# A change to a kernel

A Trainium2 kernel in raw Bass. Each change is traced through the code before it is run; then its result is given, and at the end why.

## The inputs

From the reference program:

~~~python
kernel_name = 'mk_seq_preln_d2_jaxref_r8_5f078e'
~~~

The reference program's inputs, by name, type and shape:

~~~text
L0_attn_x: float32 [4, 1024, 128]
L0_attn_Wq: float32 [1024, 128]
L0_attn_Wk: float32 [1024, 128]
L0_attn_Wv: float32 [1024, 128]
L0_attn_Wo: float32 [128, 1024]
L0_ffn_gate_w: float32 [8, 128]
L0_ffn_gate_b: float32 [8]
L0_ffn_expert_bias: float32 [8]
L0_ffn_w1: float32 [8, 128, 512]
L0_ffn_b1: float32 [8, 512]
L0_ffn_w2: float32 [8, 512, 128]
L0_ffn_b2: float32 [8, 128]
L1_attn_wq: float32 [128, 128]
L1_attn_w_down: float32 [128, 64]
L1_attn_wk_up: float32 [64, 128]
L1_attn_wv_up: float32 [64, 128]
L1_attn_wo: float32 [128, 128]
L1_ffn_gate_w: float32 [8, 128]
L1_ffn_w1: float32 [8, 128, 352]
L1_ffn_w2: float32 [8, 352, 128]
L1_ffn_w3: float32 [8, 128, 352]
L1_ffn_sw1: float32 [128, 192]
L1_ffn_sw2: float32 [192, 128]
L1_ffn_sw3: float32 [128, 192]
~~~

## The kernel

This version passes the check below. Parts that the changes do not touch are left out, as marked.

~~~python
from contextlib import ExitStack
import concourse.bass as bass
from concourse import mybir
ACT = mybir.ActivationFunctionType
ALU = mybir.AluOpType
AX_X = mybir.AxisListType.X
F32 = mybir.dt.float32
F32R = mybir.dt.float32r
BF16 = mybir.dt.bfloat16
I32 = mybir.dt.int32
U32 = mybir.dt.uint32
P = 128
D = 128
BATCH, SEQ = 4, 1024
TILES = SEQ // P
TOKENS = BATCH * SEQ
ALL_TILES = TOKENS // P
HALF = 512
LN_EPS = 1e-5
def ge(eng, sem, value):
    if isinstance(value, int) and value <= 0:
        return
    eng.wait_ge(sem, value)
def of(dram, index):
    if isinstance(index, int):
        return dram[index]
    names = "abcde"[:len(dram.shape) - 1]
    rest = " ".join(names[1:])
    return dram[bass.ds(index, 1)].rearrange(f"z {' '.join(names)} -> (z {names[0]}) {rest}")
class Kit:
    def __init__(self, nc, ctx, passed):
        self.nc, self.ctx, self.passed = nc, ctx, passed
    def scope(self, ctx):
        return Kit(self.nc, ctx, self.passed)
    def sb(self, name, shape, dt=F32):
        return self.ctx.enter_context(self.nc.sbuf_tensor(name, shape, dt))
    def ps(self, name, shape, dt=F32):
        return self.ctx.enter_context(self.nc.psum_tensor(name, shape, dt))
    def ge_apart(self, eng, sem, value):
# ... lines 40 to 176 stand in the diff
        for j in range(TILES):
            lead = max(0, j * P - half * HALF)
            if lead >= HALF:
                continue
            chunks.append((half, j, HALF - lead, at))
            at += 2 * (HALF - lead)
    return chunks, at
CHUNKS, P_COLS = chunk_plan()
# ... lines 185 to 191 stand in the diff
    DH = P // 2
    SEQ_BITS = PAIRS.bit_length() - 1
    with ExitStack() as ctx:
        k = kit.scope(ctx)
        xt = k.sb("a0_xt", [P, SEQ])
        xh = k.sb("a0_xh", [P, 2 * SEQ], F32R)
        xl = k.sb("a0_xl", [P, 2 * SEQ], F32R)
# ... lines 199 to 203 left out
        stage = k.sb("a0_stage", [P, 2, 2, SEQ], F32R)
        q_st = [k.sb(f"a0_q{i}", [P, 2, SEQ], F32R) for i in range(2)]
        kh_st = [k.sb(f"a0_kh{i}", [P, 2, SEQ], F32R) for i in range(2)]
        kl_st = [k.sb(f"a0_kl{i}", [P, 2, SEQ], F32R) for i in range(2)]
# ... lines 208 to 213 stand in the diff
        ot = k.sb("a0_ot", [P, SEQ])
# ... lines 215 to 220 stand in the diff
        wv_loaded = [sem(f"a0_wv_loaded{i}") for i in range(2)]
        wo_loaded = [sem(f"a0_wo_loaded{i}") for i in range(2)]
        w_high, w_split = sem("a0_w_high"), sem("a0_w_split")
        NAMES = ["k0", "k1", "q0", "q1", "v0", "v1"]
        proj = {n: sem(f"a0_proj_{n}") for n in NAMES}
        evac = {n: sem(f"a0_evac_{n}") for n in NAMES}
        high = {n: sem(f"a0_high_{n}") for n in NAMES[:4]}
        stacked = sem("a0_stacked")
        scored, tanh_done, exp_done, masked = (sem(f"a0_{n}") for n in ("scored", "tanh", "exp", "masked"))
        pv_done = [sem(f"a0_pv{i}") for i in range(2)]
        added = sem("a0_added")
        summed, recip, r_high, r_split = (sem(f"a0_{n}") for n in ("summed", "recip", "r_high", "r_split"))
# ... lines 233 to 241 left out
        xflat = x[:].rearrange("p t d -> p (t d)")
        def exists(u):
            return not isinstance(u, int) or 0 <= u < UNITS
        def chunk_of(buffer, i, cols=None):
            _, _, width, at = CHUNKS[i]
            a, b = cols or (0, width)
            return buffer[:, at:at + 2 * width].rearrange("p (h q) -> p h q", h=2)[:, :, a:b]
        def load_unit(sp, n, p):
            if not exists(n):
                return
            kit.ge_apart(sp, w_split, n - 1)
            sp.dma_start(w[p][:], of(w_dram, n & (PAIRS - 1))[:, 0:2, :]).then_inc(w_loaded[p], 16)
# ... lines 254 to 259 stand in the diff
            src = of(xt_dram, ((n >> SEQ_BITS) + 1) & (BATCH - 1))
            to = ((n + TILES) & (2 * TILES - 1)) * P
            for part_, x_ in ((1, xh), (2, xl)):
                sp.dma_start(x_[:, bass.ds(to, P)].bitcast(F32), src[part_][:, bass.ds(tile * P, P)])\
                    .then_inc(x_loaded, 16)
# ... lines 265 to 274 stand in the diff
                sp.dma_start(wo[p][:], of(w_dram, u & (PAIRS - 1))[:, 3, :]).then_inc(wo_loaded[p], 16)
            n, pn = u + 1, 1 - p
            if exists(n):
                kit.ge_apart(sp, proj["v1"], n - 1)
                sp.dma_start(wv[pn][:], of(w_dram, n & (PAIRS - 1))[:, 2, :]).then_inc(wv_loaded[pn], 16)
                sg = stage[:].bitcast(F32)
                A, B = slice(0, DH), slice(DH, P)
                for what, first, second in (("k", "k0", "k1"), ("q", "q0", "q1")):
                    kit.ge_apart(sp, evac[first], n + 1)
                    kit.ge_apart(sp, evac[second], n + 1)
                    if what == "q":
# ... lines 286 to 292 left out
                    for st, to, h, frm, hl in moves:
                        sp.dma_start(st[to, h, :].bitcast(F32), sg[frm, row, hl, :]).then_inc(stacked, 16)
            load_xt(sp, u + 1)
        def split_w(pool, n, p):
# ... lines 297 to 302 left out
            nc.gpsimd.tensor_tensor(wl[p][:], w[p][:, 0:2, :], wh[p][:].bitcast(F32),
                                    ALU.subtract).then_inc(w_split, 1)
        def pool_step(pool, u, p):
            for g in DIAGONAL_GROUPS:
                if exists(u):
                    kit.ge_apart(pool, exp_done, u * len(GROUPS) + g + 1)
                    for i in range(*GROUPS[g]):
                        blk = chunk_of(prob[p], i, (0, P))
                        last = nc.gpsimd.affine_select(out=blk, in_=blk, compare_op=ALU.is_ge, fill=0.0, base=0,
                                                       pattern=[[0, 2], [1, P]], channel_multiplier=-1)
                    last.then_inc(masked, 1)
                if g == 0:
                    split_w(pool, u + 2, p)
        def act_high(act, n, name):
# ... lines 317 to 322 left out
            nc.scalar.copy(stage[:, which, 0, half * HALF:(half + 1) * HALF], misc[:, half, :])\
                .then_inc(high[name], 1)
        def act_v(act, u, p, half):
# ... lines 326 to 328 left out
            nc.scalar.copy(v[p][:, half * (TILES // 2):(half + 1) * (TILES // 2), :].rearrange("p t d -> p (t d)"),
                           misc[:, half, :]).then_inc(evac[f"v{half}"], 1)
        def act_out(act, m, half):
            if not exists(m):
                return
            act.wait_ge(pv_done[half], m + 1)
            ge(act, wo_done[half], m)
# ... lines 336 to 341 stand in the diff
            g = 0
            for i in range(0, NCH, 2):
                both = (i, i + 1)
                for c in both:
                    if exists(u):
                        width = CHUNKS[c][2]
                        act.wait_ge(scored, u * NCH + c + 1)
                        nc.scalar.activation(chunk_of(prob[p], c), score_ps[:, c % 2, :, 0:width], ACT.Tanh,
                                             scale=scale / clamp).then_inc(tanh_done, 1)
# ... lines 351 to 357 left out
                if i + 2 == GROUPS[g][1]:
                    if exists(u):
                        a, (_, _, width, at) = CHUNKS[GROUPS[g][0]][3], CHUNKS[i + 1]
                        act.wait_ge(tanh_done, u * NCH + i + 2)
                        nc.scalar.activation(prob[p][:, a:at + 2 * width], prob[p][:, a:at + 2 * width], ACT.Exp,
                                             scale=clamp).then_inc(exp_done, 1)
                    g += 1
        def pe_scores(pe, u, p, i):
# ... lines 366 to 370 left out
            for h in range(2):
                for st in (kh_st, kl_st):
                    last = nc.tensor.matmul(score_ps[:, i % 2, h, 0:width], st[p][:, h, j * P:(j + 1) * P],
                                            q_st[p][:, h, q0:q0 + width], start=st is kh_st, stop=st is kl_st)
            last.then_inc(scored, 1)
        def pe_pv(pe, m, p, i):
            half, j, width, _ = CHUNKS[i]
            g = [g for g, (a, b) in enumerate(GROUPS) if a == i]
            if g and g[0] in DIAGONAL_GROUPS:
                pe.wait_ge(masked, m * 2 + DIAGONAL_GROUPS.index(g[0]) + 1)
            elif g:
                pe.wait_ge(exp_done, m * len(GROUPS) + g[0] + 1)
# ... lines 383 to 388 stand in the diff
                                      v[p][:, j, h * DH:(h + 1) * DH], chunk_of(prob[p], i)[:, h, :],
                                      start=j == 0, stop=j == last_j)
            if j == last_j:
                mm.then_inc(pv_done[half], 1)
        def pe_qk(pe, n, p, name):
# ... lines 394 to 399 stand in the diff
               {"q0": n + 1, "q1": n + 1, "k1": n - 2}.get(name, 0))
            cols = bass.ds(((n >> SEQ_BITS) & 1) * SEQ + half * HALF, HALF)
            terms = [(wh, xh), (wh, xl), (wl, xh)]
            for t, (ws, xs) in enumerate(terms):
                mm = nc.tensor.matmul(misc[:, half, :], ws[p][:, which, :], xs[:, cols],
                                      start=t == 0, stop=t == len(terms) - 1)
            mm.then_inc(proj[name], 1)
        def pe_v(pe, n, p, half):
            if exists(n + 1):
                pe.wait_ge(evac[f"q{half}"], n + 2)
# ... lines 410 to 416 stand in the diff
                mm = nc.tensor.matmul(misc[:, half, t * P:(t + 1) * P], xt[:, tile * P:(tile + 1) * P],
                                      wv[p][:], start=True, stop=True)
            mm.then_inc(proj[f"v{half}"], 1)
        def pe_sum(pe, m):
# ... lines 421 to 425 left out
            for half in range(2):
                for h in range(2):
                    row = 32 * (2 * half + h)
                    mm = nc.tensor.matmul(misc[row:row + 32, 0, :], ones[:, 0:32],
# ... lines 430 to 452 left out
        def pe_step(pe, u, p):
# ... lines 454 to 475 left out
        def dve_split(dve, n, name):
            which, half = "qk".index(name[0]), int(name[1])
            cols = slice(half * HALF, (half + 1) * HALF)
            dve.wait_ge(high[name], n + 1)
            nc.vector.tensor_tensor(stage[:, which, 1, cols], misc[:, half, :],
                                    stage[:, which, 0, cols].bitcast(F32), ALU.subtract).then_inc(evac[name], 1)
        def dve_adds(dve, m, p, g):
# ... lines 483 to 498 left out
            done = {0: 0, 1: 4, 2: 5, 3: 7}[g]
            for s, (kind, cols, a, b) in enumerate(steps):
                if kind == "acc":
                    dve.wait_ge(added, m * ADDS + done + s)
# ... lines 503 to 507 left out
        def dve_recip(dve, m):
            dve.wait_ge(summed, m + 1)
            ge(dve, bcast[1], m)
            nc.vector.reciprocal(rsum[:], misc[:, 0, :]).then_inc(recip, 1)
# ... lines 512 to 524 left out
        def dve_x_add(dve, m, half):
            dve.wait_ge(wo_done[half], m + 1)
            ge(dve, x_added[half], m)
            at = ((m >> SEQ_BITS) & (BATCH - 1)) * SEQ + half * HALF
            rows = xflat[:, bass.ds(at, HALF)]
            nc.vector.tensor_tensor(rows, rows, misc[:, half, :], ALU.add).then_inc(x_added[half], 1)
        def dve_step(dve, u, p):
# ... lines 532 to 536 left out
            for what, m, arg in order:
                if not exists(m):
                    continue
                if what == "norm":
                    dve_norm(dve, m, arg)
                elif what == "split":
                    dve_split(dve, m, arg)
                elif what == "x":
                    dve_x_add(dve, m, arg)
                elif what == "adds":
                    dve_adds(dve, m, p if m is u else 1 - p, arg)
                elif what == "recip":
                    dve_recip(dve, m)
                elif what == "r_high":
# ... lines 551 to 558 stand in the diff
                for par in range(2):
                    step(eng, it * 2 + (4 + par), par)
            for u in range(4 + 2 * looped, UNITS + 2):
                step(eng, u, u % 2)
# ... lines 563 to 585 stand in the diff
                    for h in range(2):
# ... lines 587 to 593 stand in the diff
QUADS = HEADS1 // QUAD
PARTS = 3
V_COLS, OUT_ROWS = 16, 32
class Projected:
    BUFS = 3
    ROWS = PARTS * PARTS * DH1
    def __init__(self, nc, kit):
        self.nc, self.kit = nc, kit
        self.part = [[kit.sb(f"p1_part{i}{par}", [P, PARTS, SEQ], BF16) for par in range(2)] for i in range(2)]
        self.values = [kit.sb(f"p1_values{par}", [P, QUADS, TILES, QUAD, V_COLS]) for par in range(2)]
        self.q_st = [kit.sb(f"a1_q{i}", [P, QUAD, SEQ], BF16) for i in range(self.BUFS)]
        self.k_st = [kit.sb(f"a1_k{i}", [P, QUAD, SEQ], BF16) for i in range(self.BUFS)]
        self.v_st = [kit.sb(f"a1_v{i}", [P, TILES, QUAD, V_COLS]) for i in range(self.BUFS)]
        self.identb = kit.sb("a1_identb", [P, P], BF16)
        self.page_mask = kit.sb("a1_page_mask", [P, P], BF16)
        self.ones_rows = kit.sb("a1_ones_rows", [PARTS, QUAD, SEQ], BF16)
        self.stored = [nc.alloc_semaphore(name=f"p1_stored{b}") for b in range(BATCH)]
        self.st_loaded = [nc.alloc_semaphore(name=f"a1_st_loaded{i}") for i in range(self.BUFS)]
# ... lines 612 to 615 left out
    def load_rows(self, sp, parts_dram, v_dram, n, b3):
        batch, quad = (n >> 2) & (BATCH - 1), n & (QUADS - 1)
        src = of(parts_dram, batch)
        for which, st in ((0, self.q_st), (1, self.k_st)):
            for a in range(PARTS):
                row0 = a * (PARTS * DH1)
                for b in range(PARTS):
                    part = a if which == 0 else b
                    rows = src[which * PARTS + part].rearrange("(g h d) t -> g d h t", g=QUADS, h=QUAD)
                    sp.dma_start(st[b3][row0 + b * DH1:row0 + (b + 1) * DH1, :, :], of(rows, quad))\
                        .then_inc(self.st_loaded[b3], 16)
        sp.dma_start(self.v_st[b3][:], of(of(v_dram, batch), quad)).then_inc(self.st_loaded[b3], 16)
def norm_project1(nc, kit, sem, x, ident, eps, wq_dram, wdown_dram, wk_dram, wv_dram, rope_dram, parts_dram, v_dram, kept):
    with ExitStack() as ctx:
        k = kit.scope(ctx)
        L = wdown_dram.shape[1]
# ... lines 632 to 636 left out
        stats = [k.sb(f"p1_stats{i}", [P, TILES, 6]) for i in range(2)]
        mv = [k.sb(f"p1_mv{i}", [P, TILES, 2]) for i in range(2)]
        std = [k.sb(f"p1_std{i}", [P, TILES]) for i in range(2)]
        rstd = [k.sb(f"p1_rstd{i}", [P, TILES]) for i in range(2)]
        xn = [k.sb(f"p1_xn{i}", [P, TILES, D]) for i in range(2)]
        xt = [k.sb(f"p1_xt{i}", [P, SEQ]) for i in range(2)]
# ... lines 643 to 645 left out
        turned = k.ps("p1_turned", [P, SEQ])
# ... lines 647 to 649 left out
        part, values = kept.part, kept.values
        rest = [k.sb(f"p1_rest{i}", [P, SEQ]) for i in range(2)]
        w_loaded, rope_loaded, v_set, masks_made = (sem(f"p1_{n}") for n in ("w_loaded", "rope_loaded", "v_set", "masks_made"))
        cleared, ones_made, ones_loaded = (sem(f"p1_{n}") for n in ("cleared", "ones_made", "ones_loaded"))
        stats_done, mv_done, std_done, rstd_done, xn_done = (sem(f"p1_{n}") for n in ("stats", "mv", "std", "rstd", "xn"))
        turn_done, xt_done, lat_done, lat_out, v_done, v_out = \
            (sem(f"p1_{n}") for n in ("turn", "xt", "lat", "lat_out", "v", "v_out"))
        projected, cos_done, sin_done, rot_done = (sem(f"p1_{n}") for n in ("projected", "cos", "sin", "rot"))
        hi_done, rest_done, mid_done, lo_done = (sem(f"p1_{n}") for n in ("hi", "rest", "mid", "lo"))
# ... lines 659 to 661 left out
        with nc.Block() as block:
            @block.sync
            def _(sp):
                for dst, frm in ((wd[:, 0, :], wdown_dram), (wd[:, 1, :], wdown_dram), (wq[:], wq_dram),
                                 (wk[0:L, :], wk_dram[:, 0, :]), (wk[L:P, :], wk_dram[:, 1, :]),
                                 (wv[0:L, :], wv_dram), (wv[L:P, :], wv_dram)):
                    sp.dma_start(dst, frm).then_inc(w_loaded, 16)
# ... lines 669 to 856 left out
def attention1(nc, kit, sem, ident, parts_dram, v_dram, kept, out, scale):
# ... lines 858 to 861 left out
    RING = 6
# ... lines 863 to 873 left out
        prob = [k.sb(f"a1_p{i}", [P, 2, HALF]) for i in range(RING)]
# ... lines 875 to 878 left out
        ot = k.sb("a1_ot", [P, 2, HALF])
        rs = k.sb("a1_rs", [P, TILES // 2, QUAD])
        score_ps = k.ps("a1_score", [P, 2, 2, HALF])
        out_ps = k.ps("a1_out", [P, HALF])
# ... lines 883 to 925 left out
        def load_unit(sp, n, b3, d3):
            if not exists(n):
                return
            kit.ge_apart(sp, pv_chunks, (n - BUFS + 1) * NCH)
            kept.load_rows(sp, parts_dram, v_dram, n, b3)
# ... lines 931 to 1095 left out
        def steps(eng, step):
            def plain(u):
                step(eng, u, u % BUFS, lambda k: (u + k) // BUFS)
            for u in (-1, 0):
                plain(u)
            looped = (UNITS - BUFS) // BUFS
            with eng.Fori(0, looped) as it:
                for i in range(BUFS):
                    step(eng, it * BUFS + (1 + i), (1 + i) % BUFS, lambda k, i=i: it + (1 + i + k) // BUFS)
            for u in range(1 + looped * BUFS, UNITS + 1):
                plain(u)
        with nc.Block() as block:
            @block.sync
            def _(sp):
                for b in range(1, BATCH):
                    sp.wait_ge(kept.stored[b], 16 * kept.STORES)
                steps(sp, sp_step)
            @block.gpsimd
            def _(pool):
                steps(pool, pool_step)
            @block.scalar
            def _(act):
                steps(act, act_step)
            @block.tensor
            def _(pe):
                steps(pe, pe_step)
            @block.vector
            def _(dve):
                nc.vector.memset(out_ps[:], 0.0).then_inc(out_cleared, 1)
                dve.sem_inc(rs_done, 1)
                steps(dve, dve_step)
# ... lines 1127 to 1131 left out
    def __init__(self, nc, kit, sem, tag, x, xt_all, w1_dram, w3_dram, w2_dram):
        self.nc = nc
        self.ROWS, self.NC = w2_dram.shape[:2]
        FF = w1_dram.shape[1]
        self.x, self.xt_all = x, xt_all
        self.w1, self.w3 = kit.sb(f"{tag}_w1", [P, FF]), kit.sb(f"{tag}_w3", [P, FF])
        self.w2 = kit.sb(f"{tag}_w2", [self.ROWS, self.NC, D])
        self.loads = [(self.w1, w1_dram), (self.w3, w3_dram), (self.w2, w2_dram)]
        self.silu = [kit.sb(f"{tag}_silu{i}", [self.ROWS, self.NC, HALF]) for i in range(2)]
        self.ht = [kit.sb(f"{tag}_ht{i}", [self.ROWS, self.NC, HALF]) for i in range(2)]
        self.h_ps = kit.ps(f"{tag}_h", [P, self.NC, HALF])
        self.g_ps = kit.ps(f"{tag}_g", [P, self.NC, HALF])
        self.y_ps = kit.ps(f"{tag}_y", [P, HALF])
        self.loaded = sem(f"{tag}_loaded")
        self.h_done, self.ht_done, self.silu_done, self.y_done, self.added = \
            (sem(f"{tag}_{n}") for n in ("h", "ht", "silu", "y", "added"))
# ... lines 1148 to 1181 left out
        rows = self.x[:].rearrange("p t d -> p (t d)")[:, n * HALF:(n + 1) * HALF]
        self.nc.vector.tensor_tensor(rows, rows, self.y_ps[:], ALU.add).then_inc(self.added, 1)
def dispatch(nc, kit, sem, tag, x, ident, eps, gate_dram, bias_dram, starts_dram, numbers_dram, choices, x_rows, w_loads,
             weights, tile_expert, tile_source, xt_all, shared, heads, wo_dram):
    E = gate_dram.shape[1]
# ... lines 1187 to 1196 left out
        bias = k.sb(f"{tag}_bias", [P, max(biases, 1), E])
# ... lines 1198 to 1200 left out
        stats = [k.sb(f"{tag}_stats{i}", [P, TILES, 6]) for i in range(2)]
        mv = [k.sb(f"{tag}_mv{i}", [P, TILES, 2]) for i in range(2)]
        std = [k.sb(f"{tag}_std{i}", [P, TILES]) for i in range(2)]
        rstd = [k.sb(f"{tag}_rstd{i}", [P, TILES]) for i in range(2)]
        xn = [[k.sb(f"{tag}_xn{c}{i}", [P, TILES, D + 1]) for i in range(2)] for c in range(choices)]
        xt = xt_all if xt_all is not None else k.sb(f"{tag}_xt", [P, TOKENS])
        logits = k.sb(f"{tag}_logits", [P, ALL_TILES, E])
        top = [k.sb(f"{tag}_top{c}", [P, ALL_TILES]) for c in range(choices)]
        shape = [P, TILES, E]
        at_max, left = k.sb(f"{tag}_at_max", shape), k.sb(f"{tag}_left", shape)
        first = k.sb(f"{tag}_first", [P, TILES])
# ... lines 1212 to 1214 left out
        base = [k.sb(f"{tag}_base{i}", [P, 1, E]) for i in range(BATCH + 1)]
# ... lines 1216 to 1229 left out
        turned = k.ps(f"{tag}_turned", [P, HALF])
        gate_ps = k.ps(f"{tag}_gate_ps", [P, HALF // E, E])[:, 0:TILES, :]
        rank_ps = k.ps(f"{tag}_rank_ps", [P, HALF // E, E])[:, 0:COLS + 1, :]
        loaded, numbers_loaded, starts_loaded, w_loaded = \
            (sem(f"{tag}_{n}") for n in ("loaded", "numbers_loaded", "starts_loaded", "w_loaded"))
        made, blank_made, cleared = (sem(f"{tag}_{n}") for n in ("made", "blank_made", "cleared"))
        stats_done, mv_done, std_done, rstd_done, xn_done, numbered, doubled = \
            (sem(f"{tag}_{n}") for n in ("stats", "mv", "std", "rstd", "xn", "numbered", "doubled"))
        turn_done, xt_done, gated, chosen, ranked = (sem(f"{tag}_{n}") for n in ("turn", "xt", "gated", "chosen", "ranked"))
        logits_read, placed, counted, tails_done = (sem(f"{tag}_{n}") for n in ("logits_read", "placed", "counted", "tails"))
        scattered = [sem(f"{tag}_scattered{b}") for b in range(BATCH)]
        step, exp_in, exp_done = (sem(f"{tag}_{n}") for n in ("step", "exp_in", "exp"))
# ... lines 1242 to 1261 left out
            def _(sp):
                if heads is not None:
                    sp.dma_start(wo[:], wo_dram).then_inc(wo_loaded, 16)
                sp.dma_start(gate[:], gate_dram).then_inc(loaded, 16)
                if biases:
                    sp.dma_start(bias[:], bias_dram).then_inc(loaded, 16)
                sp.dma_start(numbers[:], numbers_dram).then_inc(numbers_loaded, 16)
                sp.dma_start(starts[:], starts_dram).then_inc(starts_loaded, 16)
                if shared is not None:
                    for to, frm in shared.loads:
                        sp.dma_start(to[:], frm).then_inc(shared.loaded, 16)
                for to, frm in w_loads:
                    sp.dma_start(to[:], frm).then_inc(w_loaded, 16)
                sp.wait_ge(blank_made, 2)
                sp.dma_start(x_rows[E * REGION:E * REGION + SPARE].rearrange("n p d -> p n d"), blank[:, E:, :])\
                    .then_inc(cleared, 16)
                sp.wait_ge(tails_done, 1)
                for e in range(E):
                    tail = sp.value_load(tails[0:1, e:e + 1], min_val=0, max_val=E * REGION * P - P)
                    sp.dma_start(x_flat[bass.ds(tail, P), :], blank[:, e, :]).then_inc(cleared, 16)
                sp.wait_ge(cleared, 16 * (E + 1))
                sp.wait_ge(w_loaded, 16 * len(w_loads))
# ... lines 1284 to 1560 left out
def expert_tiles(nc, kit, sem, tag, ident, N, tile_expert, tile_source, wa_all, wb_all, NC, gated, biased, x_rows, y_entries):
    E, A = wa_all.shape[1:]
# ... lines 1563 to 1566 left out
    XS, AHEAD = 4, 3
# ... lines 1568 to 1577 left out
        turned = [k.ps(f"{tag}_turned{i}", [P, HALF]) for i in range(2)]
# ... lines 1579 to 1581 left out
        x_loaded = [sem(f"{tag}_x_loaded{i}") for i in range(XS)]
        stored = [sem(f"{tag}_stored{i}") for i in range(XS)]
        entry_done = sem(f"{tag}_entry")
        turn_done, xst_done, wa_done, wb_done, h_done, silu_done, ht_done, y_done, y_out = \
            (sem(f"{tag}_{n}") for n in ("turn", "xst", "wa", "wb", "h", "silu", "ht", "y", "y_out"))
# ... lines 1587 to 1693 left out
        def steps(eng, step):
            for u in range(-1, START):
                step(eng, u, u % XS)
            looped = (N - AHEAD - START) // XS
            with eng.Fori(0, looped) as it:
                for i in range(XS):
                    step(eng, it * XS + (START + i), (START + i) % XS)
            for u in range(START + XS * looped, N + 1):
                step(eng, u, u % XS)
        with nc.Block() as block:
            @block.sync
            def _(sp):
                for n in range(AHEAD - 1):
                    load(sp, n, n)
                steps(sp, sp_step)
            @block.gpsimd
            def _(pool):
                steps(pool, pool_step)
                for r in range(XS):
                    pool.wait_ge(stored[r], 16 * ((N + XS - 1 - r) // XS))
            @block.tensor
            def _(pe):
                steps(pe, pe_step)
            @block.scalar
            def _(act):
                steps(act, act_step)
            @block.vector
            def _(dve):
                steps(dve, dve_step)
def add_entries(nc, kit, sem, tag, x, weights, entries_dram, choices, out):
    RING = 4
    with ExitStack() as ctx:
# ... lines 1726 to 1728 left out
        added, stored = sem(f"{tag}_added"), sem(f"{tag}_stored")
        per_part = 1 if weights is None else 2
        parts = [(b, c) for b in range(BATCH) for c in range(choices)]
        with nc.Block() as block:
            @block.sync
            def _(sp):
                for n, (b, c) in enumerate(parts):
                    ge(sp, added, (n - RING + 1) * per_part)
                    first = (c * ALL_TILES + b * TILES) * P
                    sp.dma_start(got[:, n % RING, :, :],
                                 entries_dram[first:first + SEQ, :].rearrange("(t p) d -> p t d", p=P))\
                        .then_inc(arrived[n % RING], 16)
            @block.scalar
            def _(act):
                if out is not None:
                    for b in range(BATCH):
                        act.wait_ge(added, (b + 1) * choices * per_part)
                        act.dma_start(out[b].rearrange("(t p) d -> p t d", p=P), x[:, b * TILES:(b + 1) * TILES, :])\
                            .then_inc(stored, 16)
                    act.wait_ge(stored, 16 * BATCH)
            @block.vector
            def _(dve):
                for n, (b, c) in enumerate(parts):
                    dve.wait_ge(arrived[n % RING], 16 * (n // RING + 1))
                    part = got[:, n % RING, :, :]
                    if weights is not None:
                        first = c * ALL_TILES + b * TILES
                        nc.vector.tensor_tensor(part, part, weights[:, first:first + TILES].unsqueeze(2)
                                                .to_broadcast([P, TILES, D]), ALU.mult).then_inc(added, 1)
                        dve.wait_ge(added, n * per_part + 1)
                    to = x[:, b * TILES:(b + 1) * TILES, :]
                    nc.vector.tensor_tensor(to, to, part, ALU.add).then_inc(added, 1)
def tiles_of_rows(choices, experts):
    return choices * ALL_TILES + experts - 1
def ffn(nc, kit, sem, n, choices, x, ident, eps, gate_dram, bias_dram, starts_dram, numbers_dram, wa_dram, wb_dram, NC,
        shared_w, heads, wo_dram, out):
    E = gate_dram.shape[1]
# ... lines 1766 to 1769 left out
    with ExitStack() as ctx:
# ... lines 1771 to 1777 left out
        with ExitStack() as gate_ctx:
# ... lines 1779 to 1781 left out
            dispatch(nc, g, sem, f"d{n}", x, ident, eps, gate_dram, bias_dram, starts_dram, numbers_dram, choices, x_rows,
                     [(wa_all, wa_dram), (wb_all, wb_dram)], weights, tile_expert, tile_source, xt_all, shared, heads, wo_dram)
        expert_tiles(nc, k, sem, f"e{n}", ident, N, tile_expert, tile_source, wa_all, wb_all, NC, gated, not gated, x_rows,
                     y_entries)
        add_entries(nc, k, sem, f"add{n}", x, weights, y_entries, choices, out)
def transformer_kernel(nc, x_in, l0_attn_w, gate0, gate0_bias, starts0, numbers0, wa_0, wb_0,
                       wq, w_down, wk_up, wv_up, wo, rope, gate1, starts1, numbers1,
                       wa_1, wb_1, sw1, sw3, sw2, out):
    DH0, CLAMP = 64, 50.0
    with ExitStack() as ctx:
        kit = Kit(nc, ctx, ctx.enter_context(nc.semaphore("passed")))
        def in_stage(stage, *args):
            taken = []
            def sem(name):
                taken.append(nc.alloc_semaphore(name=name))
                return taken[-1]
            stage(nc, kit, sem, *args)
            nc.clear_and_free_semaphores(taken)
            nc.all_engine_barrier()
        x = kit.sb("x", [P, ALL_TILES, D])
        ident = kit.sb("ident", [P, P])
        ones = kit.sb("ones", [P, 32])
        eps = kit.sb("eps", [P, 1])
# ... lines 1805 to 1813 stand in the diff
            with ExitStack() as kept_ctx:
                kept = Projected(nc, kit.scope(kept_ctx))
                in_stage(norm_project1, x, ident, eps, wq, w_down, wk_up, wv_up, rope, parts, values, kept)
                in_stage(attention1, ident, parts, values, kept, heads, DH1 ** -0.5)
                nc.clear_and_free_semaphores(kept.all_semaphores())
                nc.all_engine_barrier()
            in_stage(ffn, 1, 2, x, ident, eps, gate1, None, starts1, numbers1, wa_1, wb_1, 3, (sw1, sw3, sw2), heads, wo, out)
# ... lines 1821 to 1831 left out
def kernel(L0_attn_x, L0_attn_Wq, L0_attn_Wk, L0_attn_Wv, L0_attn_Wo, L0_ffn_gate_w, L0_ffn_gate_b,
# ... lines 1833 to 1851 left out
    def numbers(choices, experts):
        tiles = np.concatenate([np.arange(ALL_TILES), choices * ALL_TILES + np.arange(tiles_of_rows(choices, experts))])
# ... lines 1854 to 1886 left out
    for name, array in laid_out.items():
        array = np.ascontiguousarray(array)
        arrays[f"in_{name}"] = array
        args.append(nc.dram_tensor(f"in_{name}", array.shape, mybir.dt.from_np(array.dtype), kind="ExternalInput").ap())
# ... lines 1891 to 1894 left out
~~~

## The check

Each version is built for the chip and then run in the instruction-level simulator with its race detector on. The run must end, and the outputs must be finite and agree with the reference within bounds. A version can fail by a data race, a semaphore race, a deadlock, NaN or inf, wrong values, a read of memory that it has not written, or a refusal by the build. The simulator fills memory that was never written with NaN and refuses most reads of bytes that still belong to an earlier tile.

## Change 1, to the kernel above

~~~diff
--- before.py
+++ after.py
@@ -40,137 +40,6 @@
         ge(eng, sem, value)
         if not isinstance(value, int):
             eng.sem_inc(self.passed, 1)
-def load_residual(nc, kit, sem, x_dram, x, ident, ones, eps):
-    loaded, made = sem("x_loaded"), sem("consts_made")
-    with nc.Block() as block:
-        @block.sync
-        def _(sp):
-            for b in range(BATCH):
-                sp.dma_start(x[:, b * TILES:(b + 1) * TILES, :],
-                             x_dram[b].rearrange("(t p) d -> p t d", p=P)).then_inc(loaded, 16)
-            sp.wait_ge(loaded, 16 * BATCH)
-        @block.gpsimd
-        def _(pool):
-            nc.gpsimd.memset(ident[:], 0.0).then_inc(made, 1)
-            nc.gpsimd.memset(ones[:], 1.0).then_inc(made, 1)
-            nc.gpsimd.memset(eps[:], LN_EPS).then_inc(made, 1)
-            kit.ge_apart(pool, made, 3)
-            nc.gpsimd.affine_select(out=ident[:], in_=ident[:], compare_op=ALU.not_equal, fill=1.0, base=0,
-                                    pattern=[[1, P]], channel_multiplier=-1).then_inc(made, 1)
-            kit.ge_apart(pool, made, 4)
-class Norm:
-    def __init__(self, nc, kit, sem, tag, x):
-        self.nc, self.kit = nc, kit
-        self.xflat = x[:].rearrange("p t d -> p (t d)")
-        self.stats = kit.sb(f"{tag}_stats", [P, TILES, 6])
-        self.mv = kit.sb(f"{tag}_mv", [P, TILES, 2])
-        self.mv_all = kit.sb(f"{tag}_mv_all", [P, ALL_TILES, 2])
-        self.std = kit.sb(f"{tag}_std", [P, ALL_TILES])
-        self.rstd = kit.sb(f"{tag}_rstd", [P, ALL_TILES])
-        self.centred = kit.sb(f"{tag}_centred", [P, TILES, D])
-        self.xn = [kit.sb(f"{tag}_xn{i}", [P, TILES, D]) for i in range(2)]
-        self.stats_done, self.mv_done, self.kept = (sem(f"{tag}_{n}") for n in ("stats", "mv", "mv_kept"))
-        self.std_done, self.rstd_done = sem(f"{tag}_std"), sem(f"{tag}_rstd")
-        self.centred_done, self.xn_done = sem(f"{tag}_centred"), sem(f"{tag}_xn")
-    def dve_statistics(self, dve):
-        nc = self.nc
-        mv_flat = self.mv_all[:].rearrange("p t c -> p (t c)")
-        with dve.Fori(0, BATCH) as b:
-            for t in range(TILES):
-                last = nc.vector.bn_stats(self.stats[:, t, :], self.xflat[:, bass.ds(b * SEQ + t * D, D)])
-            last.then_inc(self.stats_done, 1)
-            self.kit.ge_apart(dve, self.stats_done, b + 1)
-            for t in range(TILES):
-                last = nc.vector.bn_aggr(self.mv[:, t, :], self.stats[:, t, :])
-            last.then_inc(self.mv_done, 1)
-            dve.wait_ge(self.mv_done, b + 1)
-            nc.vector.tensor_copy(mv_flat[:, bass.ds(b * (2 * TILES), 2 * TILES)],
-                                  self.mv[:].rearrange("p t c -> p (t c)")).then_inc(self.kept, 1)
-            dve.wait_ge(self.kept, b + 1)
-        dve.wait_ge(self.std_done, 1)
-        nc.vector.reciprocal(self.rstd[:], self.std[:]).then_inc(self.rstd_done, 1)
-        dve.wait_ge(self.rstd_done, 1)
-    def act_std(self, act, eps):
-        act.wait_ge(self.kept, BATCH)
-        self.nc.scalar.activation(self.std[:], self.mv_all[:, :, 1], ACT.Sqrt, bias=eps[:, 0:1])\
-            .then_inc(self.std_done, 1)
-    def dve_xn(self, dve, b, p):
-        nc = self.nc
-        shape = [P, TILES, D]
-        rows = self.xflat[:, bass.ds(b * SEQ, SEQ)].rearrange("p (t d) -> p t d", d=D)
-        mean = self.mv_all[:].rearrange("p t c -> p (t c)")[:, bass.ds(b * (2 * TILES), 2 * TILES)]\
-            .rearrange("p (t c) -> p t c", c=2)[:, :, 0:1]
-        nc.vector.tensor_tensor(self.centred[:], rows, mean.to_broadcast(shape), ALU.subtract)\
-            .then_inc(self.centred_done, 1)
-        dve.wait_ge(self.centred_done, b + 1)
-        nc.vector.tensor_tensor(self.xn[p][:], self.centred[:],
-                                self.rstd[:, bass.ds(b * TILES, TILES)].unsqueeze(2).to_broadcast(shape), ALU.mult)\
-            .then_inc(self.xn_done, 1)
-        dve.wait_ge(self.xn_done, b + 1)
-def layernorm(nc, kit, sem, tag, x, ident, eps, xt_dram):
-    with ExitStack() as ctx:
-        k = kit.scope(ctx)
-        norm = Norm(nc, k, sem, tag, x)
-        xt = [k.sb(f"{tag}_xt{i}", [P, SEQ]) for i in range(2)]
-        high = [k.sb(f"{tag}_high{i}", [P, SEQ], F32R) for i in range(2)]
-        low = [k.sb(f"{tag}_low{i}", [P, SEQ], F32R) for i in range(2)]
-        turned = [k.ps(f"{tag}_turned{i}", [P, SEQ]) for i in range(2)]
-        turn_done, xt_done, high_done, low_done = (sem(f"{tag}_{n}") for n in ("turn", "xt", "high", "low"))
-        stored = [sem(f"{tag}_stored{i}") for i in range(2)]
-        def in_pairs(eng, step):
-            with eng.Fori(0, BATCH // 2) as it:
-                for p in range(2):
-                    step(it, it * 2 + p, p)
-        with nc.Block() as block:
-            @block.vector
-            def _(dve):
-                dve.sem_inc(turn_done, 2)
-                norm.dve_statistics(dve)
-                def low_part(it, b, p):
-                    dve.wait_ge(high_done, b + 3)
-                    dve.wait_ge(stored[p], it * 48 + 48)
-                    nc.vector.tensor_tensor(low[p][:], xt[p][:], high[p][:].bitcast(F32), ALU.subtract)\
-                        .then_inc(low_done, 1)
-                with dve.Fori(0, BATCH // 2) as it:
-                    for p in range(2):
-                        dve.wait_ge(turn_done, it * 2 + p + 1)
-                        norm.dve_xn(dve, it * 2 + p, p)
-                    for p in range(2):
-                        low_part(it, it * 2 + p, p)
-            @block.scalar
-            def _(act):
-                norm.act_std(act, eps)
-                def step(it, b, p):
-                    act.wait_ge(turn_done, b + 3)
-                    act.wait_ge(stored[p], it * 48 + 48)
-                    nc.scalar.copy(xt[p][:], turned[p][:]).then_inc(xt_done, 1)
-                    nc.scalar.copy(high[p][:], turned[p][:]).then_inc(high_done, 1)
-                in_pairs(act, step)
-            @block.tensor
-            def _(pe):
-                pe.sem_inc(high_done, 2)
-                def step(it, b, p):
-                    pe.wait_ge(norm.xn_done, b + 1)
-                    pe.wait_ge(high_done, b + 1)
-                    for t in range(TILES):
-                        last = nc.tensor.transpose(turned[p][:, t * P:(t + 1) * P], norm.xn[p][:, t, :], ident[:])
-                    last.then_inc(turn_done, 1)
-                in_pairs(pe, step)
-            @block.sync
-            def _(sp):
-                for p in range(2):
-                    sp.sem_inc(stored[p], 48)
-                def step(it, b, p):
-                    out = of(xt_dram, b)
-                    sp.wait_ge(xt_done, b + 1)
-                    sp.dma_start(out[0], xt[p][:]).then_inc(stored[p], 16)
-                    sp.wait_ge(high_done, b + 3)
-                    sp.dma_start(out[1], high[p][:].bitcast(F32)).then_inc(stored[p], 16)
-                    sp.wait_ge(low_done, b + 1)
-                    sp.dma_start(out[2], low[p][:].bitcast(F32)).then_inc(stored[p], 16)
-                in_pairs(sp, step)
-                for p in range(2):
-                    sp.wait_ge(stored[p], 48 * (1 + BATCH // 2))
 def chunk_plan():
     chunks, at = [], 0
     for half in range(2):
@@ -185,7 +54,7 @@
 NCH = len(CHUNKS)
 GROUPS = [(0, 4), (4, 6), (6, 8), (8, 12)]
 DIAGONAL_GROUPS = (0, 3)
-def attention0(nc, kit, sem, x, xt_dram, w_dram, ones, scale, clamp):
+def attention0(nc, kit, sem, x_dram, x, ident, ones, eps, xt_dram, w_dram, scale, clamp):
     PAIRS = w_dram.shape[0]
     UNITS = BATCH * PAIRS
     assert PAIRS == TILES
@@ -208,6 +77,7 @@
         v = [k.sb(f"a0_v{i}", [P, TILES, P]) for i in range(2)]
         prob = [k.sb(f"a0_p{i}", [P, P_COLS]) for i in range(2)]
         part = k.sb("a0_part", [P, 2, SEQ])
+        xn = [part[:, i, :].rearrange("p (t d) -> p t d", d=D) for i in range(2)]
         rsum = k.sb("a0_rsum", [P, HALF])
         rhl = k.sb("a0_rhl", [P, 2, HALF], F32R)
         spread = k.sb("a0_spread", [P, 2, P], F32R)
@@ -215,6 +85,18 @@
         score_ps = k.ps("a0_score", [P, 2, 2, HALF])
         out_ps = k.ps("a0_out", [P, 2, HALF])
         misc = k.ps("a0_misc", [P, 2, HALF])
+        assert P_COLS == 3 * (BATCH - 1) * SEQ
+        kept = [[prob[1][:, (3 * (b - 1) + what) * SEQ:(3 * (b - 1) + what + 1) * SEQ] for what in range(3)]
+                for b in range(1, BATCH)]
+        stats = ot[:, 0:6 * ALL_TILES].rearrange("p (t c) -> p t c", c=6)
+        mv = ot[:, 6 * ALL_TILES:8 * ALL_TILES].rearrange("p (t c) -> p t c", c=2)
+        std, rstd = ot[:, 8 * ALL_TILES:9 * ALL_TILES], ot[:, 9 * ALL_TILES:10 * ALL_TILES]
+        turned = out_ps[:].rearrange("p h c -> p (h c)")
+        in_loaded = [sem(f"a0_in_loaded{b}") for b in range(BATCH)]
+        made, stats_done, mv_done, std_done, rstd_done, xn_done = \
+            (sem(f"a0_{n}") for n in ("made", "stats", "mv", "std", "rstd", "xn"))
+        turn_done, xt_done, xh_done, xl_done = (sem(f"a0_{n}") for n in ("turn", "xt", "xh", "xl"))
+        xt_stored = [sem(f"a0_xt_stored{b}") for b in range(BATCH)]
         x_loaded = sem("a0_x_loaded")
         xt_loaded = sem("a0_xt_loaded")
         w_loaded = [sem(f"a0_w_loaded{i}") for i in range(2)]
@@ -254,6 +136,9 @@
         def load_x(sp, n):
             if not exists(n):
                 return
+            if isinstance(n, int) and n == 0:
+                for b in range(BATCH):
+                    sp.wait_ge(xt_stored[b], 48)
             kit.ge_apart(sp, proj["q1"], n)
             kit.ge_apart(sp, x_loaded, n * 32 + 32)
             tile = n & (TILES - 1)
@@ -265,10 +150,13 @@
         def load_xt(sp, n):
             if not exists(n):
                 return
+            if isinstance(n, int) and n == 0:
+                return
             kit.ge_apart(sp, proj["v1"], n)
             sp.dma_start(xt[:], of(xt_dram, (n >> SEQ_BITS) & (BATCH - 1))[0]).then_inc(xt_loaded, 16)
         def sp_step(sp, u, p):
-            load_x(sp, u + 1)
+            if not (isinstance(u, int) and u == -1):
+                load_x(sp, u + 1)
             load_unit(sp, u + 2, p)
             if exists(u):
                 kit.ge_apart(sp, wo_done[1], u - 1)
@@ -336,6 +224,9 @@
             nc.scalar.copy(ot[:, half * HALF:(half + 1) * HALF], out_ps[:, half, :]).then_inc(out_evac[half], 1)
         def act_step(act, u, p):
             act_out(act, u - 2, 1)
+            if isinstance(u, int) and u == 1:
+                for b in range(1, BATCH):
+                    act.wait_ge(xt_stored[b], 48)
             if exists(u):
                 ge(act, pv_done[1], u - 1)
                 ge(act, added, (u - 1) * ADDS)
@@ -383,6 +274,9 @@
             if j == 0:
                 ge(pe, out_evac[half], m)
                 ge(pe, evac["v1"], m + 1)
+                if isinstance(m, int) and m == 0:
+                    pe.wait_ge(xt_done, BATCH)
+                    pe.wait_ge(xl_done, BATCH)
             last_j = max(c[1] for c in CHUNKS if c[0] == half)
             for h in range(2):
                 mm = nc.tensor.matmul(out_ps[h * DH:(h + 1) * DH, half, HALF - width:HALF],
@@ -394,6 +288,9 @@
             which, half = "qk".index(name[0]), int(name[1])
             if name == "k0":
                 pe.wait_ge(x_loaded, ((n >> SEQ_BITS) << (SEQ_BITS + 5)) + 32)
+                if isinstance(n, int) and n == 0:
+                    pe.wait_ge(xh_done, 1)
+                    pe.wait_ge(xl_done, 1)
                 pe.wait_ge(w_split, n + 1)
                 ge(pe, x_added[0], n - 2)
             ge(pe, {"q0": evac["k0"], "q1": evac["k1"], "k1": x_added[1]}.get(name, evac["k0"]),
@@ -410,7 +307,10 @@
             else:
                 ge(pe, x_added[half], n - 1)
             if half == 0:
-                pe.wait_ge(xt_loaded, n * 16 + 16)
+                if isinstance(n, int) and n == 0:
+                    pe.wait_ge(xt_done, 1)
+                else:
+                    pe.wait_ge(xt_loaded, n * 16)
                 pe.wait_ge(wv_loaded[p], 16 * (n >> 1) + 16)
             for t in range(TILES // 2):
                 tile = half * (TILES // 2) + t
@@ -551,8 +451,64 @@
                     dve_r_high(dve, m)
                 else:
                     dve_r_low(dve, m)
-        def steps(eng, step):
-            for u in range(-1, 4):
+        def sp_store(sp, b):
+            first = (xt[:], xh[:, 0:SEQ].bitcast(F32), xl[:, 0:SEQ].bitcast(F32))
+            for what, done in ((0, xt_done), (1, xh_done), (2, xl_done)):
+                sp.wait_ge(done, b + 1)
+                frm = first[what] if b == 0 else kept[b - 1][what]
+                sp.dma_start(xt_dram[b, what], frm).then_inc(xt_stored[b], 16)
+        def act_deviation(act, b):
+            tiles = slice(b * TILES, (b + 1) * TILES)
+            if b == 0:
+                act.wait_ge(made, 4)
+            act.wait_ge(mv_done, (b + 1) * TILES)
+            nc.scalar.activation(std[:, tiles], mv[:, tiles, 1], ACT.Sqrt, bias=eps[:, 0:1]).then_inc(std_done, 1)
+        def act_turned(act, b):
+            act.wait_ge(turn_done, b + 1)
+            high = xh[:, 0:SEQ] if b == 0 else kept[b - 1][1].bitcast(F32R)
+            nc.scalar.copy(high, turned).then_inc(xh_done, 1)
+            if b == 0:
+                act.wait_ge(xl_done, 1)
+            nc.scalar.copy(xt[:] if b == 0 else kept[b - 1][0], turned).then_inc(xt_done, 1)
+        def pe_turn(pe, b):
+            if b == 0:
+                pe.wait_ge(made, 4)
+            pe.wait_ge(xn_done, (b + 1) * TILES)
+            ge(pe, xt_done, b)
+            if b == 1:
+                pe.wait_ge(xl_done, 1)
+            for t in range(TILES):
+                mm = nc.tensor.transpose(turned[:, t * P:(t + 1) * P], xn[b % 2][:, t, :], ident[:])
+            mm.then_inc(turn_done, 1)
+        def dve_statistics(dve, b):
+            dve.wait_ge(in_loaded[b], 16)
+            for t in range(b * TILES, (b + 1) * TILES):
+                nc.vector.bn_stats(stats[:, t, :], x[:, t, :]).then_inc(stats_done, 1)
+            for t in range(b * TILES, (b + 1) * TILES):
+                dve.wait_ge(stats_done, t + 1)
+                nc.vector.bn_aggr(mv[:, t, :], stats[:, t, :]).then_inc(mv_done, 1)
+        def dve_normed(dve, b):
+            tiles = slice(b * TILES, (b + 1) * TILES)
+            dve.wait_ge(std_done, b + 1)
+            nc.vector.reciprocal(rstd[:, tiles], std[:, tiles]).then_inc(rstd_done, 1)
+            dve.wait_ge(rstd_done, b + 1)
+            ge(dve, turn_done, b - 1)
+            for t in range(TILES):
+                at = b * TILES + t
+                nc.vector.tensor_scalar(xn[b % 2][:, t, :], x[:, at, :], mv[:, at, 0:1], rstd[:, at:at + 1],
+                                        ALU.subtract, ALU.mult).then_inc(xn_done, 1)
+        def dve_low(dve, b):
+            if b == 0:
+                dve.wait_ge(xh_done, 1)
+                nc.vector.tensor_tensor(xl[:, 0:SEQ], turned, xh[:, 0:SEQ].bitcast(F32), ALU.subtract).then_inc(xl_done, 1)
+            else:
+                dve.wait_ge(xt_done, b + 1)
+                nc.vector.tensor_tensor(kept[b - 1][2].bitcast(F32R), kept[b - 1][0], kept[b - 1][1], ALU.subtract)\
+                    .then_inc(xl_done, 1)
+        def steps(eng, step, after_first):
+            step(eng, -1, 1)
+            after_first()
+            for u in range(0, 4):
                 step(eng, u, u % 2)
             looped = (UNITS - 5) // 2
             with eng.Fori(0, looped) as it:
@@ -563,23 +519,58 @@
         with nc.Block() as block:
             @block.sync
             def _(sp):
-                for part_, x_ in ((1, xh), (2, xl)):
-                    sp.dma_start(x_[:, 0:SEQ].bitcast(F32), xt_dram[0, part_]).then_inc(x_loaded, 16)
-                load_unit(sp, 0, 0)
-                steps(sp, sp_step)
+                for b in range(BATCH):
+                    sp.dma_start(x[:, b * TILES:(b + 1) * TILES, :],
+                                 x_dram[b].rearrange("(t p) d -> p t d", p=P)).then_inc(in_loaded[b], 16)
+                    if b == 0:
+                        load_unit(sp, 0, 0)
+                sp.sem_inc(x_loaded, 32)
+                def rest():
+                    for b in range(BATCH):
+                        sp_store(sp, b)
+                    load_x(sp, 0)
+                steps(sp, sp_step, rest)
                 sp.wait_ge(x_loaded, 32 * (UNITS + 1))
             @block.gpsimd
             def _(pool):
+                nc.gpsimd.memset(ident[:], 0.0).then_inc(made, 1)
+                nc.gpsimd.memset(ones[:], 1.0).then_inc(made, 1)
+                nc.gpsimd.memset(eps[:], LN_EPS).then_inc(made, 1)
+                pool.wait_ge(made, 3)
+                nc.gpsimd.affine_select(out=ident[:], in_=ident[:], compare_op=ALU.not_equal, fill=1.0, base=0,
+                                        pattern=[[1, P]], channel_multiplier=-1).then_inc(made, 1)
                 split_w(pool, 0, 0)
-                steps(pool, pool_step)
+                steps(pool, pool_step, lambda: None)
             @block.scalar
             def _(act):
-                steps(act, act_step)
+                def rest():
+                    for b in range(1, BATCH):
+                        act_deviation(act, b)
+                        act_turned(act, b)
+                act_deviation(act, 0)
+                act_turned(act, 0)
+                steps(act, act_step, rest)
             @block.tensor
             def _(pe):
-                steps(pe, pe_step)
+                def rest():
+                    for b in range(1, BATCH):
+                        pe_turn(pe, b)
+                pe_turn(pe, 0)
+                steps(pe, pe_step, rest)
             @block.vector
             def _(dve):
+                def rest():
+                    dve_normed(dve, 1)
+                    for b in range(2, BATCH):
+                        dve_statistics(dve, b)
+                        dve_low(dve, b - 1)
+                        dve_normed(dve, b)
+                    dve_low(dve, BATCH - 1)
+                    dve.wait_ge(turn_done, BATCH)
+                dve_statistics(dve, 0)
+                dve_normed(dve, 0)
+                dve_low(dve, 0)
+                dve_statistics(dve, 1)
                 nc.vector.memset(spread[:].bitcast(F32), 0.0).then_inc(spread_made, 1)
                 dve.wait_ge(spread_made, 1)
                 for half in range(2):
@@ -587,7 +578,7 @@
                         row = 32 * (2 * half + h)
                         nc.vector.memset(spread[row:row + 1, half, h * DH:(h + 1) * DH].bitcast(F32), 1.0)\
                             .then_inc(spread_made, 1)
-                steps(dve, dve_step)
+                steps(dve, dve_step, rest)
 PAGE = 32
 HEADS1, DH1 = 16, 8
 QUAD = 4
@@ -1805,9 +1796,7 @@
         xt0 = nc.dram_tensor("xt0", [BATCH, 3, P, SEQ], F32).ap()
         parts = nc.dram_tensor("qk_parts", [BATCH, 2 * PARTS, P, SEQ], BF16).ap()
         values = nc.dram_tensor("values", [BATCH, QUADS, P, TILES, QUAD, V_COLS], F32).ap()
-        in_stage(load_residual, x_in, x, ident, ones, eps)
-        in_stage(layernorm, "ln0", x, ident, eps, xt0)
-        in_stage(attention0, x, xt0, l0_attn_w, ones, DH0 ** -0.5, CLAMP)
+        in_stage(attention0, x_in, x, ident, ones, eps, xt0, l0_attn_w, DH0 ** -0.5, CLAMP)
         in_stage(ffn, 0, 1, x, ident, eps, gate0, gate0_bias, starts0, numbers0, wa_0, wb_0, 4, None, None, None, None)
         with ExitStack() as heads_ctx:
             heads = kit.scope(heads_ctx).sb("heads", [P, ALL_TILES, D])
~~~

### Trace

1. Hunks in order.
- H1 removes `load_residual`, `Norm`, `layernorm` and their semaphores.
- H2 gives `attention0` the arguments `x_dram`, `ident`, `eps`.
- H3 names `xn[i]` as views of `part[:, i, :]`.
- H4 aliases `kept` on `prob[1]`, `stats/mv/std/rstd` on `ot`, `turned` on `out_ps` (2 banks); 18 new semaphores.
- H5: `load_x(0)` waits on every `xt_stored[b]` at 48.
- H6: `load_xt(0)` is skipped; `load_x(0)` leaves `sp_step(-1)`.
- H7: ACT waits on `xt_stored[1..3]` at u=1.
- H8: `pe_pv` waits `xt_done`, `xl_done` at 4; `pe_qk` k0 waits `xh_done`, `xl_done` at 1.
- H9: `pe_v` waits `xt_done` 1 for n=0, else `xt_loaded` at `n * 16`.
- H10 adds `sp_store`, `act_deviation`, `act_turned`, `pe_turn`, `dve_statistics`, `dve_normed`, `dve_low`; `steps` gains `after_first`.
- H11 rewrites the engine preambles.
- H12 drops two stages.

2. Shapes. Half 0 widths 512, 384, 256, 128 sum to 1280; half 1 has four of 512 plus 1280, so 3328. `P_COLS` = 2 × 4608 = 9216 = 3 × 3 × 1024, so the assert holds. `ot` aliases end at column 320 of 1024. No SBUF or PSUM tensor is added. With 8 + 3 × 3 × 1024 never exceeded, `kept[2][2]` ends at 9216 exactly.

3. Removed waits. The old stages ended in `all_engine_barrier`, which covered `x`, `ident`, `ones`, `eps` and `xt_dram`. Now `x` batch b is covered by `in_loaded[b]` 16 in `dve_statistics`, one semaphore per DMA. `eps` and `ident` are covered by `made` 4 on ACT and PE at b=0. `ones` is read by `pe_sum` after that same PE wait. `dve_x_add` writes `x` after all `rest()` reads on DVE, behind `wo_done`, which follows `xt_done` 4.

4. Statistics chain. `bn_aggr` for tile t waits `stats_done` t+1. For b=0, ACT waits `mv_done` 8; for b=3, 32. `dve_normed` waits `std_done` b+1, which lies behind `mv_done`, so the pointer scalar `mv[:, at, 0:1]` is complete; `rstd_done` b+1 covers the other scalar. Both scalars are fp32 in SBUF, the same dtype as the Trainium skill's "DVE: scalar operands, raw-bit mode, write accounting and state across instructions" requires.

5. `xn` slots. b=2 rewrites `xn[0]` after `ge(dve, turn_done, b - 1)` = 1, b=3 rewrites `xn[1]` after 2. Later writes to `part` by `dve_adds` follow `dve.wait_ge(turn_done, BATCH)`. Both directions are ordered.

6. Banks of `turned`. Could ACT and DVE read them together at b=0? The Trainium skill's "PSUM — Partial Sum Buffer" counts two readers on one bank as a collision. The order is ACT high copy, `xh_done` 1, DVE subtract, `xl_done` 1, then ACT's `act.wait_ge(xl_done, 1)` and the `xt` copy. For b≥1 `dve_low` reads only SBUF. `pe_turn(b)` waits `xt_done` b; ACT's queue is strict FIFO and `xt_done` sits on the second copy. At b=0 `xh_done` is also implied through `xl_done`. For b≥1 the high copy of batch b is followed by the `xt` copy with no wait on `xh_done`; both are reads of `turned` on one engine. `pe_pv(0)` waits `xt_done` 4 before writing `out_ps`.

7. `dve_low` for b≥1 reads `kept[b - 1][1]`, written by the copy that increments `xh_done`, yet waits only `dve.wait_ge(xt_done, b + 1)`. Does the second copy's completion cover the first? Both run on the ACT datapath in FIFO order, the signal is attached to the later engine instruction, and the passing layernorm read `xt[p]` behind `high_done` alone in the mirrored order. The FIFO statement carries this; it closes, with a small residue of doubt.

8. Counts. `xt_loaded`: `load_xt(n)` for n≥1 gives 16n; `pe_v(1)` waits 16, `pe_v(31)` waits 496. `load_xt(1)` overwrites `xt` after `proj["v1"]` 1, and SP already waited `xt_stored[0]` 48 in `load_x(0)`, so the store's read is done. `x_loaded`: `sem_inc` 32 replaces two DMAs; `load_x(0)` waits 32 and brings 64; the final 32 × 33 holds. `pe_qk(0)` meets 32 from the `sem_inc` alone, since `load_x(0)` lies behind `xt_stored[1]`, hence `turn_done` 2, which PE issues after step −1.

9. `kept` against `prob[1]`. ACT writes `prob[1]` first at u=1, behind `xt_stored[1..3]` 48; each store waits `xl_done` b+1, so DVE's reads are done too. `ot` is first written by `act_out(0, ·)` behind `pv_done`, which follows `xl_done` 4 and thus all reads of `mv` and `rstd`.

10. Deadlock around step −1. PE step −1 needs `w_split` 1 from Pool (`w_loaded` issued after the b=0 load), `xh_done`, `xl_done` 1, all produced before `steps`. SP step −1 waits on `evac` of unit 0, produced in ACT and DVE step −1. The body of `pe_step` and the `order` list of `dve_step` are left out. In `rest()`: ACT std(1) needs `mv_done` 16, issued before step −1; DVE normed(1); PE turn(1) needs `xt_done` 1; ACT copies; DVE statistics(2), low(1) needs `xt_done` 2, normed(2) needs std(2), which ACT issues after turned(1). The chain runs on to b=3 without a cycle. `pe_v(0)` half 0 needs `xt_done` 1, met early.

11. Operand legality. `nc.scalar.copy(high, turned)` reads a 1024-column fp32 PSUM span over two banks, as the old `turned[p][:]` did. `dve_low(0)` takes one PSUM input. Transposes of 128 fp32 columns each stay in one bank. New are engine writes through `kept[..].bitcast(F32R)` into an F32 tensor: bytes of `prob[1]` written as F32R, read by DVE and DMA as F32, both 4-byte aligned. The DMA source and destination are both F32, so no cast on SP. On a builder rule for such a view the Trainium skill does not say. In the other direction, `xh` and `xl` are now written by engines as F32R and read by matmuls as F32R, which matches.

12. Written-bits of `out_ps`. fp32 transposes set bits in both banks. `pe_pv` begins each half with `start=j == 0` at j=0, width 512, on partitions 0–63 and 64–127 separately, so each group clears its own quadrants and overwrites the full bank width.

13. Values. `tensor_scalar` computes (x − mean) × rstd as before; high is the F32R rounding of `turned`, low is `xt` minus high. Store order 0, 1, 2 matches `src[part_]` and `[0]`. `load_x(0)` writes columns 1024–1151 from batch 1, after its store.

14. Weighing. No fault certain on every schedule shows in the printed lines. The riskiest new access is the reuse of `prob[1]` and `out_ps`, closed by `act.wait_ge(xt_stored[b], 48)` and `pe.wait_ge(xt_done, BATCH)`. Remaining doubts are the read in step 7 and the F32R view in step 11. The forecast is a pass.

Verdict before the run: it passes the check (chance of passing: 66 in 100).

### Result

The version passed the check. It also gave the right result on a Trainium2 chip.

## Why change 1 passed

A near version failed with a data race:

~~~text
PsumBankConflict: PSUM bank conflict (core 0): DVE READ(a0_out) and the earlier Activation READ(a0_out) both use PSUM bank 4, partitions 0-31, and nothing orders them: the earlier instruction is Activation instruction #3 and engine DVE is only synchronized with Activation instructions through #2.
Prior Instruction I-647 : ACT TensorCopy out=[dt.float32@a0_xt_set:[[1024, 128], [1, 1024]]] in=[dt.float32@a0_out_set:[[1024, 128], [1, 1024]]]  update:S[a0_xt]++1
[cut]
~~~

From that version to this one (the hunks that bear on the fault; 5 others are left out):

~~~diff
--- before.py
+++ after.py
@@ -470,4 +468,6 @@
             high = xh[:, 0:SEQ] if b == 0 else kept[b - 1][1].bitcast(F32R)
             nc.scalar.copy(high, turned).then_inc(xh_done, 1)
+            if b == 0:
+                act.wait_ge(xl_done, 1)
             nc.scalar.copy(xt[:] if b == 0 else kept[b - 1][0], turned).then_inc(xt_done, 1)
         def pe_turn(pe, b):
@@ -498,7 +499,11 @@
                                         ALU.subtract, ALU.mult).then_inc(xn_done, 1)
         def dve_low(dve, b):
-            dve.wait_ge(xh_done, b + 1)
-            to, high = (xl[:, 0:SEQ], xh[:, 0:SEQ].bitcast(F32)) if b == 0 else (kept[b - 1][2].bitcast(F32R), kept[b - 1][1])
-            nc.vector.tensor_tensor(to, turned, high, ALU.subtract).then_inc(xl_done, 1)
+            if b == 0:
+                dve.wait_ge(xh_done, 1)
+                nc.vector.tensor_tensor(xl[:, 0:SEQ], turned, xh[:, 0:SEQ].bitcast(F32), ALU.subtract).then_inc(xl_done, 1)
+            else:
+                dve.wait_ge(xt_done, b + 1)
+                nc.vector.tensor_tensor(kept[b - 1][2].bitcast(F32R), kept[b - 1][0], kept[b - 1][1], ALU.subtract)\
+                    .then_inc(xl_done, 1)
         def steps(eng, step, after_first):
             step(eng, -1, 1)
~~~

The tightest place is `turned`, the view of `out_ps`. At b=0 both ScalarE and VectorE read it. The Trainium skill's "PSUM — Partial Sum Buffer" gives the rule: two engines on one bank and quadrant at once collide, two readers included.

The code puts the three reads in a chain. ACT runs `nc.scalar.copy(high, turned)` and raises `xh_done`. DVE passes `dve.wait_ge(xh_done, 1)`, subtracts from `turned` and raises `xl_done`. ACT passes `act.wait_ge(xl_done, 1)` and only then copies into `xt`. For b≥1, `dve_low` waits on `xt_done` and subtracts `kept[b - 1][1]` from `kept[b - 1][0]`, both in SBUF, so DVE no longer touches the bank.

The near version lacked that ACT wait, and its `dve_low` read `turned` for every b behind `xh_done` alone. Its message names I-647, the ACT copy from `a0_out` into `a0_xt` that raises `a0_xt`, as Activation instruction #3. DVE was synchronized only through #2, the high copy by the code's order. The message is cut before it names the DVE instruction. The printed DVE read of `a0_out` that waits only on `xh_done` 1, and so only on #2, is the subtract in `dve_low` at b=0. The same pair would recur for b≥1 there (not run).

The trace in hindsight. Step 6 decided it: it asked whether ACT and DVE could read `turned` together and closed on `act.wait_ge(xl_done, 1)` and the SBUF-only `dve_low` for b≥1. Step 14 ranked the reuse of `prob[1]` and `out_ps` above that pair.

One bound is false: step 2's "8 + 3 × 3 × 1024" is 9224, while `prob[1]` has 9216 columns.

The result settles both doubts: the read behind `xt_done` alone (step 7) raised no race, and the `bitcast(F32R)` write (step 11) built; the chip run gave right values. Steps 3, 5, 8, 9 and 10 rested partly on left-out lines: `wo_done`, the `part` writes, the writers of `ot`, the step orders.

To carry over. When a change lets ScalarE and VectorE both read one PSUM bank and quadrant, check that every read of it on one engine is ordered against every read of it on the other, including a second copy issued after the one that was waited on.
